# A change to a kernel

A Trainium2 kernel in raw Bass. Each change is traced through the code before it is run; then its result is given, and at the end why.

## The inputs

The reference program's inputs, by name, type and shape:

~~~text
x: float32 [8, 128, 256]
ctx_2048: float32 [8, 128, 256]
L0_attn_w_qkv: float32 [256, 768]
L0_attn_w_o: float32 [256, 256]
L0_xattn_ssm_kernel: float32 [16, 256]
L0_xattn_D: float32 [16]
L0_ffn_w_gate: float32 [1024, 256]
L0_ffn_w_up: float32 [1024, 256]
L0_ffn_w_down: float32 [256, 1024]
L0_ffn_ln_weight: float32 [1024]
L1_attn_Wx: float32 [96, 256]
L1_attn_Wdt: float32 [256, 64]
L1_attn_bdt: float32 [256]
L1_attn_A_log: float32 [256, 16]
L1_attn_D: float32 [256]
L1_xattn_ln_w: float32 [256]
L1_xattn_ln_b: float32 [256]
L1_xattn_wq: float32 [2048, 256]
L1_xattn_wq_scale: float32 []
L1_xattn_q_in_scale: float32 [256]
L1_xattn_wqx: float32 [2048, 256]
L1_xattn_wqx_scale: float32 []
L1_xattn_qx_in_scale: float32 [256]
L1_xattn_wk: float32 [1024, 256]
L1_xattn_wk_scale: float32 []
L1_xattn_k_in_scale: float32 [256]
L1_xattn_wv: float32 [1024, 256]
L1_xattn_wv_scale: float32 []
L1_xattn_v_in_scale: float32 [256]
L1_xattn_w_kv_x: float32 [2048, 256]
L1_xattn_qln_w: float32 [128]
L1_xattn_qln_b: float32 [128]
L1_xattn_kln_w: float32 [128]
L1_xattn_kln_b: float32 [128]
L1_xattn_qxln_w: float32 [128]
L1_xattn_qxln_b: float32 [128]
L1_xattn_kxln_w: float32 [128]
L1_xattn_kxln_b: float32 [128]
L1_xattn_wproj: float32 [256, 4096]
L1_xattn_proj_w_scale: float32 []
L1_xattn_proj_in_scale: float32 []
L1_xattn_proj_smooth: float32 [4096]
L1_ffn_router_w: float32 [16, 256]
L1_ffn_w_gate: float32 [16, 256, 176]
L1_ffn_w_up: float32 [16, 256, 176]
L1_ffn_w_down: float32 [16, 176, 256]
L1_ffn_sh_gate: float32 [256, 704]
L1_ffn_sh_up: float32 [256, 704]
L1_ffn_sh_down: float32 [704, 256]
L1_ffn_sh_gate_w: float32 [256, 1]
~~~

## The kernel

This version passes the check below. Parts that the changes do not touch are left out, as marked.

~~~python
import math
from contextlib import ExitStack
import concourse.bass as bass
from concourse import mybir
ALU = mybir.AluOpType
ACT = mybir.ActivationFunctionType
AX = mybir.AxisListType
F32 = mybir.dt.float32
BF16 = mybir.dt.bfloat16
U16 = mybir.dt.uint16
B, S, D = 8, 128, 256
P = 128
# ... lines 13 to 18 left out
DTR, NST = 64, 16
# ... lines 20 to 23 left out
MC = -(-FM // P)
# ... lines 25 to 32 left out
def wait(eng, sem, n):
    if n > 0:
        eng.wait_ge(sem, n)
# ... lines 36 to 45 left out
    def take(self, shape, dt=F32):
        n = math.prod(shape)
        words = n if dt == F32 else (n + 1) // 2
        ap = self.t[:, self.at:self.at + words]
        self.at += words
        if dt != F32:
            ap = ap.bitcast(dt)
        if len(shape) == 2:
            ap = ap.rearrange("p (a b) -> p a b", b=shape[1])
        if len(shape) == 3:
            ap = ap.rearrange("p (a b c) -> p a b c", b=shape[1], c=shape[2])
        return ap
# ... lines 58 to 75 left out
        self.ps = ctx.enter_context(nc.psum_tensor("ps", [P, 8, 512], F32))
# ... lines 77 to 180 left out
def attention(k):
    a, ps = k.a, k.ps
    A = Arena(k.arena)
# ... lines 184 to 306 left out
    def scalar(act, link):
        def values(b):
            act.wait_ge(qkv_psum, b + 1)
            wait(act, mixed, 2 * (b - 1))
            act.copy(v1[:, b % 2 * NH0:(b % 2 + 1) * NH0, 0:HD0],
                     ps[:, 1, 0:D].rearrange("p (h d) -> p h d", d=HD0)).then_inc(v_ready, 1)
        def turned_qk(b):
            act.wait_ge(qkT_psum, b + 1)
            wait(act, scores, 2 * b)
            act.copy(qkT.rearrange("p (e c) t -> p e (c t)", e=2), ps[:, 2:4, :]).then_inc(qkT_ready, 1)
# ... lines 317 to 320 left out
        def turned_p(b, g):
            act.wait_ge(pT_psum, 2 * b + g + 1)
            wait(act, mixed, 2 * b + g - 1)
            act.copy(pT[:, g * HH:(g + 1) * HH, :].rearrange("p (a h) t -> p a (h t)", a=2),
                     ps[:, 4 + 2 * g:6 + 2 * g, :]).then_inc(pT_ready, 1)
        def turned_mix(b, g):
            act.wait_ge(mixed, 2 * b + g + 1)
            wait(act, backed, 2 * (b - 1) + g + 1)
            act.copy(oU[:, g, :], ps[:, 4 + 2 * g, 0:2 * P]).then_inc(oU_ready, 1)
        def turned_o(b):
            act.wait_ge(oT_psum, b + 1)
            wait(act, out_psum, b)
            act.copy(oT.rearrange("p c t -> p (c t)"), ps[:, 1, D:2 * D]).then_inc(oT_ready, 1)
# ... lines 334 to 486 left out
    a, ps = k.a, k.ps
# ... lines 488 to 491 left out
    A = Arena(k.arena)
# ... lines 493 to 630 left out
def ffn(k):
    a, ps = k.a, k.ps
    A = Arena(k.arena)
# ... lines 634 to 752 left out
    def scalar(act, link):
        def front(b):
            act.wait_ge(xqT_psum, b + 1)
            wait(act, up_psum, b - 1)
            act.copy(xqT[b % 2].rearrange("p c t -> p (c t)"),
# ... lines 758 to 768 left out
        def turned(b):
            act.wait_ge(hqT_psum, b + 1)
            wait(act, down_psum, b - 1)
            act.copy(hqT[b % 2].rearrange("p c t -> p (c t)"),
# ... lines 773 to 786 left out
            silu(b)
            if b + 1 < B:
                front(b + 1)
            if b:
                square(b - 1)
            if b in (4, 6):
                act.wait_ge(sq_done, b)
                k.proj.square(act, 10 + b // 2, k.junk)
                act.wait_ge(k.proj.squared, 11 + b // 2)
        square(B - 1)
        act.wait_ge(sq_done, B)
        for b in range(B):
            turned(b)
            if b + 2 < B:
                rounded(b + 2)
            if b < 2:
                k.proj.square(act, 14 + b, k.junk)
    def tensor(pe):
        pe.wait_ge(k.ternary_ready, 3)
        def front(b):
            pe.wait_ge(xq_ready, b + 1)
            wait(pe, silu_ready, b - 1)
            for c in range(KC):
                last = pe.transpose(ps[:, GATE[b % 2], 0:P].bitcast(BF16)[:, c * P:(c + 1) * P],
                                    xq[b % 2][:, c * P:(c + 1) * P], k.ident_bf[:, :])
            last.then_inc(xqT_psum, 1)
        def project(b, w, bank, done):
            for n in range(2):
                for c in range(KC):
                    last = pe.matmul(ps[:, bank + n, :], xqT[b % 2][:, c, :], w[:, c, n * 512:n * 512 + 512],
                                     start=(c == 0), stop=(c == KC - 1))
            last.then_inc(done, 1)
        front(0)
        for b in range(B):
            pe.wait_ge(xqT_ready, b + 1)
            project(b, gate, GATE[b % 2], gate_psum)
            if b == 0:
                pe.wait_ge(k.x_done, 2)
            if b + 1 < B:
                front(b + 1)
            wait(pe, h_raw, b - 1)
            project(b, up, UP[b % 2], up_psum)
        def turn(b):
            pe.wait_ge(hq_ready, b + 1)
            wait(pe, hqT_ready, b - 1)
            for c in range(FC):
                last = pe.transpose(ps[:, 4 + b % 2, :].bitcast(BF16)[:, c * P:(c + 1) * P],
                                    hq[b % 2][:, c * P:(c + 1) * P], k.ident_bf[:, :])
            last.then_inc(hqT_psum, 1)
        turn(0)
        for b in range(B):
            if b + 1 < B:
                turn(b + 1)
            pe.wait_ge(hqT_ready, b + 1)
            if b < 2:
                pe.wait_ge(h_raw, B)
            wait(pe, added, b - 1)
            for c in range(FC):
                last = pe.matmul(ps[:, 6 + b % 2, 0:D], hqT[b % 2][:, c, :], down[:, c, :], start=(c == 0),
                                 stop=(c == FC - 1))
            last.then_inc(down_psum, 1)
    def gpsimd(pool, link):
        def root(n, first, last):
            some = slice(first, last)
            pool.wait_ge(sq_done, last)
            link(pool.tensor_scalar(hms[:, some], ss[:, some], 1.0 / FF, 1e-6, ALU.mult, ALU.add))
            pool.tensor_tensor(hr[:, some], hms[:, some], minus_half[:, some], ALU.pow).then_inc(rms_ready, 1)
        link(pool.memset(minus_half, -0.5))
        pool.wait_ge(lnw_loaded, 16)
        for b in range(B):
            pool.wait_ge(h_raw, b + 1)
            pool.tensor_tensor(h[b], raw[b % 2], lnw, ALU.mult).then_inc(h_ready, 1)
            if b == FIRST:
                root(0, 0, FIRST)
        root(1, FIRST, B)
    return {"sync": sync, "vector": vector, "scalar": scalar, "tensor": tensor, "gpsimd": gpsimd}
def scan(k):
    a, ps = k.a, k.ps
    N = B * S
    A = Arena(k.arena)
# ... lines 867 to 873 stand in the diff
    unsplit = [A.take([k.proj.SPLIT]), k.XN[:, 0:k.proj.SPLIT // D, :].rearrange("p b d -> p (b d)")]
    A = Arena(k.arena, 15080)
    wx = A.take([KC, DTR + 2 * NST])
    bdt, dskip = A.take([KC]), A.take([KC])
    decay = A.take([KC, NST])
    one = A.take([2 * NST])
    assert A.at <= 15360, A.at
    pick = k.skip_bf[:, :]
    wdt = Arena(k.arena, 18432).take([D])
    w = k.proj
    dt_rows = state[1]
    R0, R1 = DTR, DTR + 2 * NST
    K3 = 3 * 2 * NST
    rest = state[0][R0:R1, :]
    high = state[1][R0:R1, 0:N // 2].bitcast(BF16)
    middle = state[1][R0:R1, N // 2:].bitcast(BF16)
    tmp = [read[0], read[1]]
    acc = k.XN.rearrange("p b d -> p (b d)").rearrange("p (c n) -> p c n", c=KC)
    w_loaded = k.sem("sc_w_loaded")
    low_psum = k.sem("sc_low_psum")
    low_ready = k.sem("sc_low_ready")
    dt_psum = k.sem("sc_dt_psum")
    dt_abs = k.sem("sc_dt_abs")
    dt_relu = k.sem("sc_dt_relu")
    dt_log = k.sem("sc_dt_log")
    dt_ready = k.sem("sc_dt_ready")
    acc_ready = k.sem("sc_acc_ready")
    parts_ready = k.sem("sc_parts_ready")
    pick_ready = k.sem("sc_pick_ready")
    b_psum = k.sem("sc_b_psum")
    c_psum = k.sem("sc_c_psum")
    dA_ready = k.sem("sc_dA_ready")
    dBx_ready = k.sem("sc_dBx_ready")
    state_ready = k.sem("sc_state_ready")
    c_taken = k.sem("sc_c_taken")
    read0_ready = k.sem("sc_read0_ready")
    read1_ready = k.sem("sc_read1_ready")
    summed = k.sem("sc_summed")
    out_psum = k.sem("sc_out_psum")
# ... lines 913 to 918 stand in the diff
                         (bdt, a["bdt"].rearrange("p c o -> p (c o)")),
                         (dskip, a["D1"].rearrange("p c o -> p (c o)")),
                         (decay, a["A_log"])):
            sp.dma_start(dst, src).then_inc(w_loaded, 16)
    def vector(dve, link):
        k.norm_vector(dve, link, 6, early=B - 1)
        for t in dA:
            last = dve.memset(t.rearrange("p (b s) -> p b s", s=S)[:, :, 0:1], 0.0)
        link(last)
        k.cross_constants(dve, link)
        def softplus(c):
            dve.wait_ge(dt_log, c + 1)
            dve.wait_ge(dt_relu, c + 1)
            dve.tensor_tensor(dt[:, c, :], dt[:, c, :], tmp[c], ALU.add).then_inc(dt_ready, 1)
        def scaled(c):
            dve.wait_ge(dt_ready, c + 1)
            link(dve.tensor_tensor(dtx[:, c, :], dt[:, c, :], k.XT[:, c, :], ALU.mult))
        dve.wait_ge(low_psum, 2)
        rows = banks(6)[R0:R1, :]
        link(dve.tensor_copy(high, rows))
        link(dve.tensor_tensor(rest, rows, high, ALU.subtract))
        link(dve.tensor_copy(middle, rest))
        dve.tensor_copy(parts[0:2 * NST, :], high)
        dve.tensor_copy(parts[2 * NST:4 * NST, :], middle)
        dve.tensor_tensor(parts[4 * NST:6 * NST, :], rest, middle, ALU.subtract).then_inc(parts_ready, 1)
        for c in range(KC):
            dve.wait_ge(dt_abs, c + 1)
# ... lines 946 to 960 stand in the diff
            dve.tensor_tensor_scan(state[c], dA[c], product, 0.0, ALU.mult, ALU.add).then_inc(state_ready, 1)
# ... lines 962 to 969 stand in the diff
        dve.scalar_tensor_tensor(acc[:, 0, :], k.XT[:, 0, :], dskip[:, 0:1], banks(4), ALU.mult,
                                 ALU.add).then_inc(acc_ready, 1)
        for j in range(2):
            half = slice(512 * j, 512 * j + 512)
            dve.wait_ge(summed, len(STEPS) + j)
            dve.scalar_tensor_tensor(acc[:, 1, half], k.XT[:, 1, half], dskip[:, 1:2], ps[:, 6 + j, :], ALU.mult,
                                     ALU.add).then_inc(acc_ready, 1)
        for j in range(4):
            if j == 2:
                k.norm_apply(dve, link, 7, k.X, [0])
            dve.wait_ge(out_psum, j + 1)
            last = dve.tensor_tensor(k.X[:, 2 * j:2 * j + 2, :].rearrange("p b d -> p (b d)"),
                                     k.X[:, 2 * j:2 * j + 2, :].rearrange("p b d -> p (b d)"),
                                     ps[:, j, :], ALU.add)
            if j == 0:
                link(last)
                k.norm_stats(dve, link, k.X, [0])
        link(last)
        dve.sem_inc(k.x_done, 1)
    def scalar(act, link):
        k.norm_scalar(act, 6)
        act.wait_ge(w_loaded, 80)
        link(act.activation(decay, decay, ACT.Exp))
        link(act.activation(decay, decay, ACT.Copy, scale=-1.0))
        k.turn_scalar(act, 2)
        for j in range(2):
            act.wait_ge(low_psum, j + 1)
            act.copy(dt_rows[0:DTR, 512 * j:512 * j + 512], ps[0:DTR, 6 + j, :]).then_inc(low_ready, 1)
        for c in range(KC):
            act.wait_ge(dt_psum, c + 1)
            act.activation(tmp[c], banks(2 + 2 * c), ACT.Abs, bias=bdt[:, c:c + 1]).then_inc(dt_abs, 1)
            act.wait_ge(dt_abs, c + 1)
            link(act.activation(tmp[c], tmp[c], ACT.Exp, scale=-1.0))
        for c in range(KC):
            act.activation(tmp[c], tmp[c], ACT.Ln, bias=1.0).then_inc(dt_log, 1)
        for i, (n, c) in enumerate(STEPS):
            if i < 2:
                act.wait_ge(dt_ready, i + 1)
            wait(act, state_ready, i - 1)
            act.activation(dA[i % 2].rearrange("p (b s) -> p b s", s=S)[:, :, 1:],
                           dt[:, c, :].rearrange("p (b s) -> p b s", s=S)[:, :, 1:], ACT.Exp,
                           scale=decay[:, c, n:n + 1]).then_inc(dA_ready, 1)
            if i < len(w.chunks):
                w.split_scalar(act, i, unsplit[i % 2])
# ... lines 1014 to 1020 stand in the diff
        for j in range(2):
            pe.wait_ge(k.xt_ready, 10 + 2 * j)
            for c in range(KC):
                last = pe.matmul(ps[0:R1, 6 + j, :], wx[:, c, :], k.XT[:, c, 512 * j:512 * j + 512], start=(c == 0),
                                 stop=(c == KC - 1))
            last.then_inc(low_psum, 1)
        for c in range(KC):
            for j in range(2):
                if c == 0:
                    pe.wait_ge(low_ready, j + 1)
                last = pe.matmul(ps[:, 2 + 2 * c + j, :], wdt[0:DTR, c * P:(c + 1) * P],
                                 dt_rows[0:DTR, 512 * j:512 * j + 512], start=True, stop=True)
            last.then_inc(dt_psum, 1)
        def spread(n, first, bank, done):
            for j in range(2):
                last = pe.matmul(ps[:, bank + j, :], pick[0:K3, first + n:first + n + 1].broadcast_to([K3, P]), parts[0:K3, 512 * j:512 * j + 512],
                                 start=True, stop=True)
            last.then_inc(done, 1)
        def accumulate(i):
            n, c = STEPS[i]
            pe.wait_ge(read1_ready if c else read0_ready, n + 1)
            for j in range(2):
                last = pe.matmul(ps[:, 4 + 2 * c + j, :], k.ident[:, :], read[i % 2][:, 512 * j:512 * j + 512],
                                 start=(n == 0), stop=(n == NST - 1), skip_group_check=True)
                if i == len(STEPS) - 1:
                    last.then_inc(summed, 1)
            if i < len(STEPS) - 1:
# ... lines 1048 to 1065 stand in the diff
            for c in range(KC):
                last = pe.transpose(ps[:, b // 2, (b % 2) * D + c * P:(b % 2) * D + (c + 1) * P],
                                    acc[:, c, b * S:(b + 1) * S], k.ident[:, :])
            if b % 2:
                last.then_inc(out_psum, 1)
    def gpsimd(pool, link):
        M = 2 * NST
        pool.tensor_tensor(one[0:K3, :], k.ident[0:K3, 0:M], k.ident[0:K3, M:2 * M], ALU.add).then_inc(pick_ready, 1)
        pool.wait_ge(pick_ready, 1)
        pool.tensor_tensor(one[0:K3, :], one[0:K3, :], k.ident[0:K3, 2 * M:3 * M], ALU.add).then_inc(pick_ready, 1)
        pool.wait_ge(pick_ready, 2)
        pool.tensor_copy(pick[0:K3, :], one[0:K3, :]).then_inc(pick_ready, 1)
        w.total_pool(pool, link)
        for i, (n, c) in enumerate(STEPS):
            if i < len(w.chunks):
                w.split_pool(pool, i, unsplit[i % 2])
# ... lines 1082 to 1088 stand in the diff
    ORDER = ("q", "qx", "k", "v")
    COLS = {"q": NQ * HD, "qx": NQ * HD, "k": G * HD, "v": G * HD}
    SPLIT = 1024
    RANGE = 60000.0
    def __init__(self, k):
        self.k = k
        self.base, at = {}, 0
        for m in ("q", "k", "v", "qx"):
            self.base[m] = at
            at += KC * self.COLS[m]
        self.kvx_at = at
        self.ct = k.CT[:, :, :].rearrange("p c n -> p (c n)")
        self.kvx = k.wide[:, at:at + KC * 2 * G * HD].rearrange("p (c n) -> p c n", c=KC)
        self.in_scale = k.sb("in_scale", [P, KC, 4])
        self.w_scale = k.sb("w_scale", [P, 4])
        self.proj_scale = k.sb("proj_scale", [P, 2])
        self.norm2 = k.sb("norm2", [P, 24])
        self.norm2_all = k.sb("norm2_all", [P, 24])
        self.total = k.sb("total", [P, 9])
        self.ranged = k.sb("ranged", [P, 9])
        self.factor = k.sb("factor", [P, KC, 4])
        self.head_mean = k.sb("head_mean", [P, 12, G])
        self.loaded = k.sem("pw_loaded")
        self.proj_loaded = k.sem("pw_proj_loaded")
        self.squared = k.sem("pw_squared")
        self.meaned = k.sem("pw_meaned")
        self.centred = k.sem("pw_centred")
        self.summed = k.sem("pw_summed")
        self.factors_ready = k.sem("pw_factors_ready")
        self.scaled = k.sem("pw_scaled")
        self.split = k.sem("pw_split")
        self.centring = [self.raw(m, c)[:, n:n + G * HD] for m in ("q", "qx", "k") for c in range(KC)
                         for n in range(0, self.COLS[m], G * HD)]
        self.centring += [self.kvx[:, c, 0:G * HD] for c in range(KC)]
        self.chunks = [(k.wide, self.base[m] + c * self.COLS[m] + n, self.factor[:, c, j:j + 1])
                       for j, m in enumerate(self.ORDER) for c in range(KC)
                       for n in range(0, self.COLS[m], self.SPLIT)]
        self.chunks += [(k.wide, n, self.ranged[:, 4:5])
                        for n in range(self.kvx_at, self.kvx_at + KC * 2 * G * HD, self.SPLIT)]
        self.chunks += [(self.ct, n, self.ranged[:, 5:6]) for n in range(0, KC * B * S, self.SPLIT)]
        self.chunks += [(k.side, n, self.ranged[:, 6:7]) for n in range(0, 2 * NQ * D, self.SPLIT)]
    def raw(self, m, c):
        at = self.base[m] + c * self.COLS[m]
        return self.k.wide[:, at:at + self.COLS[m]]
    def parts(self, tensor, at):
        lo = at // self.SPLIT * self.SPLIT
        both = tensor[:, lo:lo + self.SPLIT].bitcast(mybir.dt.float16)
        return both[:, at - lo:self.SPLIT], both[:, self.SPLIT + at - lo:]
    def load(self, sp):
        a = self.k.a
        sp.dma_start(self.in_scale[:, :, :], a["in_scales"]).then_inc(self.loaded, 16)
        sp.dma_start(self.w_scale[:, :], a["w_scales"].broadcast_to([P, 4])).then_inc(self.loaded, 16)
        sp.dma_start(self.proj_scale[:, :], a["proj_scales"].broadcast_to([P, 2])).then_inc(self.loaded, 16)
        for m in self.ORDER:
            w = self.k.wide[:, self.base[m]:self.base[m] + KC * self.COLS[m]].rearrange("p (c n) -> p c n", c=KC)
            sp.dma_start(w, a["w" + m].rearrange("(c p) n -> p c n", p=P)).then_inc(self.loaded, 16)
        sp.dma_start(self.kvx, a["w_kv_x"].rearrange("(c p) n -> p c n", p=P)).then_inc(self.loaded, 16)
    def load_proj(self, sp):
        sp.dma_start(self.k.side[:, :].rearrange("p (c n) -> p c n", n=D),
                     self.k.a["wproj"].rearrange("(c p) n -> p c n", p=P)).then_inc(self.proj_loaded, 16)
    def square(self, act, i, junk):
        if i == 0:
            act.wait_ge(self.centred, 10)
        if i == 8:
            act.wait_ge(self.centred, len(self.centring))
            act.wait_ge(self.k.ctx_loaded, 32)
        if i == 12:
            act.wait_ge(self.proj_loaded, 16)
        wait(act, self.squared, i)
        if i < 8:
            m, c = self.ORDER[i // 2], i % 2
            n = self.COLS[m]
            act.activation(junk[:, 0:n], self.raw(m, c), ACT.Square, scale=self.in_scale[:, c, i // 2:i // 2 + 1],
                           accum_out=self.norm2[:, i:i + 1]).then_inc(self.squared, 1)
        elif i < 12:
            src = self.kvx[:, i % 2, :] if i < 10 else self.k.CT[:, i % 2, :]
            act.activation(junk[:, 0:src.shape[1]], src, ACT.Square,
                           accum_out=self.norm2[:, i:i + 1]).then_inc(self.squared, 1)
        else:
            act.activation(junk, self.k.side[:, 2048 * (i - 12):2048 * (i - 11)], ACT.Square,
# ... lines 1169 to 1180 left out
    def total_pool(self, pool, link):
# ... lines 1182 to 1184 left out
        pool.partition_all_reduce(n2[:, :], self.norm2[:, :], P,
                                  bass.bass_isa.ReduceOp.add).then_inc(self.summed, 1)
        pool.wait_ge(self.summed, 1)
# ... lines 1188 to 1203 left out
    def split_scalar(self, act, i, tmp):
# ... lines 1205 to 1209 left out
        act.mul(tmp, tensor[:, at:at + self.SPLIT], scale).then_inc(self.scaled, 1)
        act.wait_ge(self.scaled, 2 * i + 1)
        act.copy(self.parts(tensor, at)[0], tmp).then_inc(self.scaled, 1)
    def split_pool(self, pool, i, tmp):
        tensor, at, _ = self.chunks[i]
        hi, lo = self.parts(tensor, at)
        pool.wait_ge(self.scaled, 2 * i + 2)
        pool.tensor_tensor(lo, tmp, hi, ALU.subtract).then_inc(self.split, 1)
class Moe:
# ... lines 1219 to 1221 left out
    def __init__(self, k, at):
# ... lines 1223 to 1258 left out
        self.scaled = k.sem("mo_scaled")
# ... lines 1260 to 1274 left out
    def home(self, up, u):
        if not up:
            return self.k.wide, KC * P * u
        for tensor, at, u0, n in self.homes[1:]:
            if u0 <= u < u0 + n:
                return tensor, at + KC * P * (u - u0)
    def chunk(self, v):
        u = self.PAIR * (v // 2)
        tensor, at = self.home(v % 2, u)
        return tensor[:, at:at + self.words(u, self.PAIR)]
    def parts(self, up, u):
        u0 = u // self.PAIR * self.PAIR
        tensor, at = self.home(up, u0)
        n = self.words(u0, self.PAIR)
        both = tensor[:, at:at + n].bitcast(mybir.dt.float16)
# ... lines 1290 to 1343 left out
    def scale(self, dve, v):
# ... lines 1345 to 1350 left out
        dve.tensor_scalar(self.unsplit(v)[:, 0:c.shape[1]], c, self.ranged[:, v % 2:v % 2 + 1], None,
                          ALU.mult).then_inc(self.scaled, 1)
    def high_part(self, act, v):
        c = self.chunk(v)
        n = c.shape[1]
        act.wait_ge(self.scaled, v + 1)
        act.copy(c.bitcast(mybir.dt.float16)[:, 0:n], self.unsplit(v)[:, 0:n]).then_inc(self.high, 1)
# ... lines 1358 to 1360 left out
        both = c.bitcast(mybir.dt.float16)
# ... lines 1362 to 1389 left out
    def take_turned(self, act, h, r, out):
# ... lines 1391 to 1394 left out
        act.copy(self.xT, out).then_inc(self.xt_copied, 1)
        act.copy(self.xhi[h][:, :, 2 * r * S:(2 * r + 2) * S].rearrange("p c (b s) -> p c b s", b=2),
# ... lines 1397 to 1461 left out
def cross(k):
    a, ps, w, moe = k.a, k.ps, k.proj, k.moe
    NG, QH, KH = 4 * B, 8, 4
    BLK = MAXB * HD
    A = Arena(k.arena)
# ... lines 1467 to 1586 left out
    def tensor(pe):
# ... lines 1588 to 1710 left out
        blocks.spread(pe, 0)
# ... lines 1712 to 1714 left out
        blocks.spread(pe, 1)
# ... lines 1716 to 1856 left out
    def scalar(act, link):
# ... lines 1858 to 1900 left out
        def take_pT(g, t):
# ... lines 1902 to 1904 left out
            act.copy(flat(pT[t]), ps[:, 4 + t, :]).then_inc(pT_ready, 1)
# ... lines 1906 to 2005 left out
class Blocks:
    COMB_BANK, OUT_BANK = 6, 4
    def __init__(self, k):
        self.k, self.moe, self.ps = k, k.moe, k.ps
        A = Arena(k.arena, 1920)
# ... lines 2011 to 2038 left out
    def spread(self, pe, n):
        moe, (h, j), m = self.moe, self.order[n], self.rows(n)
        if j == 0:
            pe.wait_ge(moe.combT_ready, 2 * h + 2)
            pe.wait_ge(moe.pick_ready, 3)
        wait(pe, self.gated_ready, n)
        pe.matmul(self.ps[0:m, self.COMB_BANK, :], moe.pick[0:49, j * P:j * P + m], moe.combT[h][0:49], start=True,
                  stop=True).then_inc(self.comb_psum, 1)
# ... lines 2047 to 2083 left out
def experts(k):
    ps, moe, blocks = k.ps, k.moe, k.blocks
    SPARE = ps[:, 7, :]
    N = 2 * MC
    def tensor(pe):
        for n in range(N):
            if n > 2:
                blocks.project(pe, n, 0)
            if n > 1:
                blocks.spread(pe, n)
# ... lines 2094 to 2105 left out
        blocks.lower(pe, N - 1)
    def vector(dve, link):
        for n in range(N):
# ... lines 2109 to 2125 left out
    def scalar(act, link):
# ... lines 2127 to 2129 left out
        for n in range(N):
# ... lines 2131 to 2185 left out
def kernel(**inputs):
# ... lines 2187 to 2194 left out
    arrays = {
# ... lines 2196 to 2201 left out
        "pick": np.repeat(np.concatenate([np.eye(32, NST), np.eye(32, NST), np.eye(NST)]).astype(f32), P, axis=1),
# ... lines 2203 to 2244 left out
~~~

## The check

Each version is built for the chip and then run in the instruction-level simulator with its race detector on. The run must end, and the outputs must be finite and agree with the reference within bounds. A version can fail by a data race, a semaphore race, a deadlock, NaN or inf, wrong values, a read of memory that it has not written, or a refusal by the build. The simulator fills memory that was never written with NaN and refuses most reads of bytes that still belong to an earlier tile.

## Change 1, to the kernel above

~~~diff
--- before.py
+++ after.py
@@ -867,7 +867,7 @@
     dt = A.take([KC, N])
     dtx = A.take([KC, N])
     dA = [A.take([N]) for _ in range(2)]
-    dBx, c_copy = A.take([N]), A.take([N])
+    c_copy = A.take([N])
     state = [A.take([N]) for _ in range(2)]
     read = [A.take([N]) for _ in range(2)]
     parts = A.take([N], BF16)
@@ -913,6 +913,8 @@
     STEPS = [(n, c) for n in range(NST) for c in range(KC)]
     def banks(i):
         return ps[:, i:i + 2, :].rearrange("p a b -> p (a b)")
+    def home(n, c):
+        return 2 * ((n + c) % 2)
     def sync(sp):
         sp.wait_ge(k.x_done, 2)
         for dst, src in ((wx, a["Wx"].rearrange("(c p) n -> p c n", p=P)), (wdt[0:DTR], a["Wdt"]),
@@ -946,15 +948,13 @@
             dve.tensor_scalar(dt[:, c, :], banks(2 + 2 * c), bdt[:, c:c + 1], 0.0, ALU.add,
                               ALU.max).then_inc(dt_relu, 1)
         softplus(0)
+        softplus(1)
         scaled(0)
+        scaled(1)
         for i, (n, c) in enumerate(STEPS):
-            if i == 1:
-                softplus(1)
-                scaled(1)
-            dve.wait_ge(b_psum, n + 1)
-            wait(dve, state_ready, i - 1)
-            product = banks(0) if c else dBx
-            dve.tensor_tensor(product, dtx[:, c, :], banks(0), ALU.mult).then_inc(dBx_ready, 1)
+            product = banks(home(n, c))
+            dve.wait_ge(b_psum, i + 1)
+            dve.tensor_tensor(product, dtx[:, c, :], product, ALU.mult).then_inc(dBx_ready, 1)
             dve.wait_ge(dBx_ready, i + 1)
             dve.wait_ge(dA_ready, i + 1)
             wait(dve, read1_ready if c else read0_ready, n)
@@ -962,8 +962,8 @@
             if c:
                 dve.wait_ge(state_ready, i + 1)
                 dve.wait_ge(c_taken, n + 1)
-                wait(dve, summed, i - 1)
-                dve.tensor_tensor(read[1], state[1], banks(2), ALU.mult).then_inc(read1_ready, 1)
+                wait(dve, summed, 2 * n - 1)
+                dve.tensor_tensor(read[1], state[1], banks(home(n, 0)), ALU.mult).then_inc(read1_ready, 1)
         dve.wait_ge(k.xt_psum, 12)
         dve.wait_ge(w.split, len(w.chunks))
         dve.wait_ge(summed, len(STEPS) - 1)
@@ -1014,7 +1014,7 @@
             if c:
                 act.wait_ge(c_psum, n + 1)
                 wait(act, read0_ready, n)
-                act.copy(c_copy, banks(2)).then_inc(c_taken, 1)
+                act.copy(c_copy, banks(home(n, 0))).then_inc(c_taken, 1)
     def tensor(pe):
         k.turn_tensor(pe, 3, 2)
         pe.wait_ge(w_loaded, 80)
@@ -1048,18 +1048,24 @@
                 last.then_inc(summed, 1)
         pe.wait_ge(pick_ready, 3)
         pe.wait_ge(parts_ready, 1)
-        spread(0, 0, 0, b_psum)
+        spread(0, 0, home(0, 0), b_psum)
         pe.wait_ge(dt_relu, 2)
-        spread(0, NST, 2, c_psum)
+        spread(0, 0, home(0, 1), b_psum)
         for n in range(NST):
+            if n:
+                accumulate(2 * n - 1)
+            pe.wait_ge(state_ready, 2 * n + 1)
+            spread(n, NST, home(n, 0), c_psum)
+            if n:
+                accumulate(2 * n - 2)
             if n + 1 < NST:
                 pe.wait_ge(state_ready, 2 * n + 2)
-                spread(n + 1, 0, 0, b_psum)
+                spread(n + 1, 0, home(n + 1, 0), b_psum)
                 pe.wait_ge(read1_ready, n + 1)
                 pe.wait_ge(c_taken, n + 1)
-                spread(n + 1, NST, 2, c_psum)
-            accumulate(2 * n)
-            accumulate(2 * n + 1)
+                spread(n + 1, 0, home(n + 1, 1), b_psum)
+        accumulate(len(STEPS) - 2)
+        accumulate(len(STEPS) - 1)
         for b in range(B):
             if b in (0, 4):
                 pe.wait_ge(acc_ready, 2 + b // 4)
@@ -1082,7 +1088,7 @@
             if c == 0:
                 pool.wait_ge(c_taken, n + 1)
                 pool.wait_ge(state_ready, i + 1)
-                wait(pool, summed, i - 1)
+                wait(pool, summed, 2 * n)
                 pool.tensor_tensor(read[0], state[0], c_copy, ALU.mult).then_inc(read0_ready, 1)
     return {"sync": sync, "vector": vector, "scalar": scalar, "tensor": tensor, "gpsimd": gpsimd}
 class Projections:
~~~

### Trace

1. The hunks, in order.
 - Arena: `dBx` goes, so `c_copy`, `state`, `read`, `parts` and `unsplit[0]` each start 1024 words lower.
 - `home(n, c)` names PSUM bank pair 0-1 or 2-3.
 - Vector: `softplus(1)` and `scaled(1)` move ahead of the loop. Products are formed in place in PSUM. The wait is `b_psum` i+1, the `state_ready` i-1 wait goes, and `read[1]` waits `summed` 2n-1.
 - Scalar: the C copy reads `banks(home(n, 0))`.
 - Tensor: B is spread twice per n, and the C spread and `accumulate` are reordered.
 - Pool: `read[0]` waits `summed` 2n.

2. Space and addresses. In words, `dt` is 0-2047, `dtx` 2048-4095, `dA` 4096-6143, `c_copy` 6144-7167, `state` 7168-9215, `read` 9216-11263, `parts` 11264-11775 and `unsplit[0]` 11776-12799. The old end was 13824. The weights at 15080 and `wdt` at 18432 have fixed offsets and do not overlap. All aliases (`dt_rows`, `rest`, `high`, `middle`, `tmp`) are derived from the tile names and move along. Every new address lies inside the range scan already occupied. Neighbouring phases' tiles there are left out; the printed gates are `x_done` and the norm and turn chain, which the change leaves alone.

3. Which bank holds what? `home(0,0)`=0, `home(0,1)`=2, `home(1,0)`=2, `home(1,1)`=0, `home(2,0)`=0. In general `home(n+1,0)` = `home(n,1)` and `home(n+1,1)` = `home(n,0)`. PE order:
 - Start: B0 to 0 (`b_psum` 1), `dt_relu` 2, B0 to 2 (`b_psum` 2).
 - n=0: `state_ready` 1, C0 to 0; `state_ready` 2, B1 to 2 (`b_psum` 3); `read1_ready` 1 and `c_taken` 1, B1 to 0 (`b_psum` 4).
 - n=1: accumulate(1); `state_ready` 3, C1 to 2; accumulate(0); `state_ready` 4, B2 to 0 (5); then B2 to 2 (6).
 - n=15: accumulate(29), C15 to 2, accumulate(28); after the loop accumulate(30), accumulate(31).
 `b_psum` ends at 2+30=32, and step i waits i+1, at most 32. Step 2 waits 3 and reads bank 2 = `home(1,0)`; step 3 waits 4 and reads bank 0 = `home(1,1)`. The counts name the right banks.

4. Can PE overwrite a product before its scan reads it? C_n goes to `home(n,0)` after `state_ready` 2n+1, which step 2n's scan raises. B_{n+1} goes to `home(n+1,0)` = `home(n,1)` after `state_ready` 2n+2, step 2n+1's scan. Can the second B_{n+1} overwrite C_n? It waits `read1_ready` n+1 and `c_taken` n+1, the two readers of C_n. The removed `wait(dve, state_ready, i - 1)` guarded `dBx` reuse; the PE waits now carry that duty.

5. Can two engines meet in one bank? The Trainium skill's PSUM page counts even two reads as a collision. While PE writes C_n to `home(n,0)`, Vector is on step (n,1) in the other pair. The scalar copy of C_n is also in `home(n,0)`, after `c_psum` n+1. Vector opens that pair for `read[1]` only after `c_taken` n+1. PE's next B goes to the other pair meanwhile. Accumulation is in 4-7. No pair is shared.

6. First use of the banks: 2-5 hold the dt products. Vector's `tensor_scalar` waits `dt_abs` c+1, so `dt_relu` 2 means both readers of both pairs are finished, and PE waits it before touching bank 2. Bank 6 held the low rows, read under `low_ready` and `parts_ready`, both waited by PE before accumulate(1).

7. `summed` under the new order 1,0,3,2,... accumulate(2m+1) makes it 2m+1 and accumulate(2m) makes it 2m+2, for m up to 14. Writing `read[1]` at n needs accumulate(2n-1), which gives 2n-1: the wait is 2n-1. Writing `read[0]` at n needs accumulate(2n-2), which gives 2n: the wait is 2n. Middle trip n=7: accumulate(13) gives 13, accumulate(12) gives 14, and the waits are 13 and 14. At the end accumulate(30) gives 31, and the last one increments per half to 32 and 33. Vector waits 31 before `banks(4)`, then 32 and 33 for banks 6 and 7. All match. Only PE increments it, in order.

8. Does the earlier wait order close a cycle? At PE iteration n, accumulate(2n-1) needs `read1_ready` n, already waited. `state_ready` 2n+1 needs `b_psum` 2n+1 (issued in iteration n-1), `dA_ready` 2n+1, and `read0_ready` n. Pool's (n-1) product needs `c_taken` n, `state_ready` 2n-1 and `summed` 2n-2, and PE supplies the last in iteration n-1 by accumulate(2n-4). accumulate(2n-2) needs `read0_ready` n, which the scan already needed. `read1_ready` n+1 needs `summed` 2n-1, given at the top of iteration n. For scalar at i=2n+1, `state_ready` 2n comes before the dA write, then `c_psum` n+1 depends on dA_ready 2n+1, already issued at i=2n. No cycle there.
 The split work sits between on scalar and Pool. `split_scalar`'s opening lines are left out. Its printed order against the C copy is unchanged, and the C copy now depends on nothing later than step 2n.

9. The moved softplus: `softplus(1)` waits `dt_log` 2 and `dt_relu` 2. Both Ln instructions precede scalar's loop, so neither needs a step. `tmp[1]` is `read[1]`, and its first overwrite is at step 1, later on the same queue with `dt_ready` 2 waited by `scaled(1)`. `tmp[0]` is written by Pool only after `state_ready` 1. `scaled(1)` reads `XT` row 1, covered by `low_psum` 2, whose matmuls read both rows.

10. In-place legality: the multiply takes `dtx` from SBUF and one fp32 PSUM operand, and writes fp32 PSUM. The Trainium skill's PSUM page allows one PSUM tensor input and 4-byte writes. The scan then waits `dBx_ready` i+1, so the same-engine read-after-write has its semaphore. B and C are both spread with `start=True`, so the Vector-written data is overwritten rather than added to.

11. State and copy reuse: the `state[c]` overwrite waits `read0_ready` or `read1_ready` n. `dA[i % 2]` is rewritten after `state_ready` i-1, which covers step i-2. `c_copy` waits `read0_ready` n. The tail transposes write banks 0-3 after `acc_ready` 2, behind Vector's last `read[1]` and hence behind `c_taken` 16.

12. No fault was found. The riskiest access is the second B spread over C_n in `home(n,0)`, closed by `pe.wait_ge(read1_ready, n + 1)` with `pe.wait_ge(c_taken, n + 1)`. What remains is the left-out neighbours of the shifted arena tiles and the hidden split waits. The forecast is a pass.

Verdict before the run: it passes the check (chance of passing: 90 in 100).

### Result

The version passed the check. It also gave the right result on a Trainium2 chip.

## Why change 1 passed

A near version failed with a data race:

~~~text
PsumBankConflict: PSUM bank conflict (core 0): DVE READ(ps) and the earlier Activation READ(ps) both use PSUM bank 0, partitions 0-31, and nothing orders them: the earlier instruction is Activation instruction #187 and engine DVE is only synchronized with Activation instructions through #184.
Prior Instruction I-3796 : ACT TensorCopy wait:S[sc_c_psum]>=1 out=[dt.float32@arena_set+6144:[[18688, 128], [1, 1024]]] in=[dt.float32@ps_set:[[4096, 128], [1, 1024]]]  update:S[sc_c_taken]++1
[cut]
~~~

From that version to this one:

~~~diff
--- before.py
+++ after.py
@@ -962,5 +962,5 @@
             if c:
                 dve.wait_ge(state_ready, i + 1)
-                dve.wait_ge(c_psum, n + 1)
+                dve.wait_ge(c_taken, n + 1)
                 wait(dve, summed, 2 * n - 1)
                 dve.tensor_tensor(read[1], state[1], banks(home(n, 0)), ALU.mult).then_inc(read1_ready, 1)
~~~

It holds because in the step loop no two engines open one of the bank pairs 0-1 and 2-3 at once, although B, the in-place product and C now share those two pairs. The most exposed spot is C in `home(n, 0)`: Activation copies it with `act.copy(c_copy, banks(home(n, 0)))` and Vector multiplies from the same pair into `read[1]`. The Trainium skill's PSUM page says that two different engines on one bank and 32-partition quadrant collide, reads against reads included, so a data-only wait is not enough. `dve.wait_ge(c_taken, n + 1)` keeps Vector out until the copy has completed.

The near version waited `c_psum` n+1 there, which shows only that PE has written C. Its message names the Activation copy waiting `sc_c_psum` >= 1, from `ps` offset 0 (bank 0, so n = 0, `home(0, 0)`) into arena word 6144, which is `c_copy`. The Vector instruction is not printed in full; it is likely the first `read[1]` multiply, the one behind the differing line.

PE is kept off C by `read1_ready` and `c_taken`, both n+1, before the second B of n+1. B counts end at 2 + 2·15 = 32, as the last step asks.

The trace in hindsight. The forecast was right. Step 5 decided it: it applied the read-against-read rule and named `c_taken` as what keeps Vector off the pair during the Activation copy, which is the conflict of the near version. Step 12 ranked the neighbouring PE overwrite first, closed partly by the same semaphore. The recounts stand: 6144 for `c_copy` (the message prints it too), 13824 for the old end, `b_psum` 32, `summed` 31, 32 and 33. Steps 2 and 8 rested on left-out lines: other phases' tiles beside the moved arena tiles, and the opening of `split_scalar`. The simulator pass settles both for the checker; the chip run gave the right result.

To carry over. When values are moved to share PSUM banks, check every pair of engines per bank and 32-partition quadrant, two readers included: the second reader must wait for the first reader's completion, and the writer's semaphore alone does not give that.
